# A change to a kernel

A Trainium2 kernel in raw Bass. Each change is traced through the code before it is run; then its result is given, and at the end why.

## The inputs

From the reference program:

~~~python
kernel_name = 'mk_perceiver_d1_seqx_r2_d7e19f'
~~~

The reference program's inputs, by name, type and shape:

~~~text
x: float32 [64, 32, 2048]
ctx_4096: float32 [64, 257, 2048]
L0_attn_Wq: float32 [2048, 64, 32]
L0_attn_bq: float32 [64, 32]
L0_attn_Wk: float32 [2048, 64, 1]
L0_attn_bk: float32 [64, 1]
L0_attn_Wv: float32 [2048, 64, 1]
L0_attn_bv: float32 [64, 1]
L0_ffn_weight_q3: int32 [131072, 32]
L0_ffn_weight_ranges: float16 [131072, 2]
L0_ffn_bias: float16 [2048]
~~~

## The kernel

This version passes the check below. Parts that the changes do not touch are left out, as marked.

~~~python
from contextlib import ExitStack
import concourse.bass as bass
from concourse import mybir
F32 = mybir.dt.float32
F16 = mybir.dt.float16
BF16 = mybir.dt.bfloat16
I32 = mybir.dt.int32
NS = 4
LEVELS = 7.0
ALU = mybir.AluOpType
ACT = mybir.ActivationFunctionType
AX = mybir.AxisListType
P = 128
EPS = 1e-5
LO = 2048.0
class Shared:
    def __init__(self, xa, x2, last, row_slots, xb, w_low_last, prod, w_high_last, keysT, w_high_2, xn1T, step_of, least_of, rng,
                 qkv, top, den, num, rden, o, q_rows, ranges, rng_loaded, rows_loaded, range_step, ranges_ready,
                 scaled, w_ready):
        self.xa, self.x2 = xa, x2
        self.last, self.row_slots = last, row_slots
        self.xb, self.w_low_last = xb, w_low_last
        self.prod, self.w_high_last = prod, w_high_last
        self.keysT, self.w_high_2 = keysT, w_high_2
        self.xn1T, self.step_of, self.least_of, self.rng = xn1T, step_of, least_of, rng
# ... lines 26 to 30 left out
def wait(eng, sem, value):
    if isinstance(value, int) and value <= 0:
        return
    eng.wait_ge(sem, value)
def pass_by(eng, passed):
    eng.sem_inc(passed, 1)
def at(eng, value):
    return value if isinstance(value, int) else eng.snap(value)
def late(i, turns):
    return not isinstance(i, int) or i >= turns
def chain(eng, sem, base):
    state = [0]
    def link(instruction):
        state[0] += 1
        instruction.then_inc(sem, 1)
        eng.wait_ge(sem, base + state[0])
    return link
def build(nc, x, ctx_kv, Wq, bq, Wk, bk, Wv, bv, q3, ranges, bias, out):
    B, Q, D = x.shape
    K = ctx_kv.shape[1]
    DH, H = Wq.shape[1], Wq.shape[2]
    NB = P // Q
    NT = B // NB
    DC = D // P
    KC = K // P
    DB = D // 512
    CPB = 512 // P
    NW = 3 * DH
    GROUP = q3.shape[1]
    G = D // GROUP
    assert K == KC * P + 1 and D == DH * H and NT % 2 == 0
    x_tok = x.rearrange("b q d -> (b q) d")
    out_tok = out.rearrange("b q d -> (b q) d")
    x2_dram = nc.dram_tensor("x2_scratch", (B * Q, D), F32).ap()
    with ExitStack() as ctx:
        def sb(name, shape, dt):
            return ctx.enter_context(nc.sbuf_tensor(name, shape, dt))
        def sem(name):
            return ctx.enter_context(nc.semaphore(name))
# ... lines 70 to 72 left out
        OT = D // P
        xa = sb("xa", [P, 2, D], F32)
        last = sb("last", [P, 2, D], F32)
        xb = sb("xb", [P, 2, D], F32)
        prod = sb("prod", [P, 2 * D], F32)
        xn1T = sb("xn1T", [P, DC, P], F32)
        keysT = sb("keysT", [P, 2 * D], F32)
        steps = xn1T[:].rearrange("p c n -> p (c n)")
        shared = Shared(
            xa=xa, x2=xa,
            last=last, row_slots=[last[:, n, :] for n in range(2)] + [keysT[:, n * D:(n + 1) * D] for n in range(2)],
            xb=xb, w_low_last=xb[:].rearrange("p a d -> p (a d)").bitcast(F16)
                               .rearrange("p (c n) -> p c n", n=512),
            prod=prod[:].rearrange("p (s q k) -> p s q k", s=NS, k=DH),
            w_high_last=prod[:].bitcast(F16).rearrange("p (c n) -> p c n", n=512),
            keysT=keysT[:], w_high_2=keysT[:].bitcast(F16).rearrange("p (c n) -> p c n", n=512),
            xn1T=xn1T,
# ... lines 90 to 106 left out
        attention(nc, ident, consts, consts_ready, x_tok, ctx_kv, Wq, bq, Wk, bk, Wv, bv, x2_dram, shared,
                  NT, NB, Q, D, DC, KC, DB, CPB, DH, H, NW, GROUP, G)
        feed_forward(nc, ident, consts, x2_dram, bias, out_tok, shared, NT, D, DC, DB, CPB, DH, H, GROUP, G)
EARLY_ROWS = 8
def row_slot(t):
    return t % 4 if t < EARLY_ROWS else t % 2
def rows_landed(t):
    return 16 * (t // 4 + 1 if t < EARLY_ROWS else (t - EARLY_ROWS) // 2 + EARLY_ROWS // 4 + 1)
def scale_rows(nc, dve, w, t, GROUP, G):
    rows = w.row_slots[row_slot(t)]
    dve.wait_ge(w.rows_loaded[row_slot(t)], rows_landed(t))
    nc.vector.tensor_tensor(rows.rearrange("p (g r) -> p g r", r=GROUP),
                            rows.bitcast(I32).rearrange("p (g r) -> p g r", r=GROUP),
                            w.step_of[:, t, :].unsqueeze(2).broadcast_to((P, G, GROUP)),
                            ALU.mult).then_inc(w.scaled, 1)
def add_least(nc, pool, w, t, GROUP, G):
    pool.wait_ge(w.scaled, t + 1)
    rows = w.row_slots[row_slot(t)].rearrange("p (g r) -> p g r", r=GROUP)
    nc.gpsimd.tensor_tensor(rows, rows, w.least_of[:, t, :].unsqueeze(2).broadcast_to((P, G, GROUP)),
                            ALU.add).then_inc(w.w_ready, 1)
def norm_factors(nc, pool, link, stats, factors, consts):
    v, y, a, r, nb = (factors[:, n:n + 1] for n in range(5))
    minus_half, eps, three_halves, minus_one = (consts[:, n:n + 1] for n in range(4))
    link(nc.gpsimd.tensor_tensor(v, stats[:, 1:2], eps, ALU.add))
    link(nc.gpsimd.tensor_tensor(y, v, minus_half, ALU.pow))
    link(nc.gpsimd.tensor_tensor(a, y, y, ALU.mult))
    link(nc.gpsimd.tensor_tensor(a, a, v, ALU.mult))
    link(nc.gpsimd.tensor_tensor(a, a, minus_half, ALU.mult))
    link(nc.gpsimd.tensor_tensor(a, a, three_halves, ALU.add))
    link(nc.gpsimd.tensor_tensor(r, y, a, ALU.mult))
    link(nc.gpsimd.tensor_tensor(a, stats[:, 0:1], r, ALU.mult))
    return nc.gpsimd.tensor_tensor(nb, a, minus_one, ALU.mult)
NORM_LINKS = 8
NORM_CONSTS = (-0.5, EPS, 1.5, -1.0)
CONSTS_READY = 6
def attention(nc, ident, consts, consts_ready, x_tok, ctx_kv, Wq, bq, Wk, bk, Wv, bv, x2_dram, shared,
              NT, NB, Q, D, DC, KC, DB, CPB, DH, H, NW, GROUP, G):
    SCALE = float(DH) ** -0.5
    DS = DH // NS
    K0 = KC * P
    WRING = 3
    XN2_PAIR = 4
    PROJECT_AT = 8
    PV_ORDER = tuple(range(1, DB)) + (0,)
    EXP_AFTER = (1, 3, 5, 7)
    W_EARLY = 3
    with ExitStack() as ctx:
        def sb(name, shape, dt=F32):
            return ctx.enter_context(nc.sbuf_tensor(name, shape, dt))
        def psum(name, shape):
            return ctx.enter_context(nc.psum_tensor(name, shape, F32))
        def sem(name):
            return ctx.enter_context(nc.semaphore(name))
        xa, xb, xn1T, last, prod = shared.xa, shared.xb, shared.xn1T, shared.last, shared.prod
        qkv, top, den, num, rden, o = shared.qkv, shared.top, shared.den, shared.num, shared.rden, shared.o
        keys = sb("keys", [P, DB + 1, NB, KC, 512])
        xn = sb("xn", [P, D])
        xn2T = sb("xn2T", [P, DC, P])
        keysT = shared.keysT.rearrange("p (r b k) -> p r b k", b=NB, k=K0)
        wqkv = sb("wqkv", [P, DC, NW])
        bias_qkv = sb("bias_qkv", [P, NW])
        wstage = [xb[:, 1, :]] + [prod[:, 2 * h:2 * h + 2].rearrange("p s q k -> p (s q k)")
                                         for h in range(2)]
        junk = sb("junk", [P, D], BF16)
        probs = sb("probs", [P, K0])
        probsT = sb("probsT", [P, KC, P])
        bn1 = sb("bn1", [P, DB, 6])
        bn2 = sb("bn2", [P, DB, 6])
        mv1 = sb("mv1", [P, 2])
        mv2 = sb("mv2", [P, 2])
        nf1 = sb("nf1", [P, 5])
        nf2 = sb("nf2", [P, 5])
        s_last = sb("s_last", [P, 2])
        row = sb("row", [P, 8])
        kext = sb("kext", [P, 2])
        qlow = sb("qlow", [P, DH])
        bank = [psum(f"bank{n}", [P, 512]) for n in range(4)]
        scores = psum("scores", [P, 512])
        pvb = [psum(f"pv{n}", [P, 512]) for n in range(2)]
        qkv_sums = psum("qkv_sums", [P, 512])
        x_loaded = [sem(f"x_loaded{n}") for n in range(2)]
        last_loaded = [sem(f"last_loaded{n}") for n in range(2)]
        keys_loaded = [sem(f"keys_loaded{n}") for n in range(DB + 1)]
        w_loaded = [sem(f"w_loaded{n}") for n in range(WRING)]
        small_loaded = sem("small_loaded")
        wkv_loaded = sem("wkv_loaded")
        w_summed = sem("w_summed")
        bank_full = [sem(f"bank_full{n}") for n in range(4)]
        bank_emptied = [sem(f"bank_emptied{n}") for n in range(4)]
# ... lines 196 to 199 left out
        probsT_read = sem("probsT_read")
        pv_filled = sem("pv_filled")
        pv_emptied = sem("pv_emptied")
        stats1_ready = sem("stats1_ready")
# ... lines 204 to 211 left out
        residual_ready = sem("residual_ready")
# ... lines 213 to 221 left out
        softmax_step = sem("softmax_step")
# ... lines 223 to 233 left out
        def xn1_use(i):
            return 1 if isinstance(i, int) and i == 0 else i * 10
        def pair_use(i, j):
            if isinstance(i, int) and i == 0:
                return j + 2
            return i * 10 + (j + 1 if j < XN2_PAIR else j + 2)
        def xn2_use(i):
            return i * 10 + (XN2_PAIR + 1) if not isinstance(i, int) or i < NT else i * 10
        def tiles(eng, tile):
            tile(0, 0)
            tile(1, 1)
            with eng.Fori(1, NT // 2 - 1) as j:
                tile(j * 2, 0)
                tile(j * 2 + 1, 1)
            tile(NT - 2, 0)
            tile(NT - 1, 1)
        def landed(i, p):
            return i * 8 + (16 - 8 * p)
        def slot(d, p):
            return DB if d == 0 and p == 1 else d
        def keys_landed(i, p, d):
            return landed(i, p) * NB if d == 0 else (i + 1) * (16 * NB)
        block = ctx.enter_context(nc.Block())
        @block.sync
        def _(sp):
            def load_x(i, p, freed=0):
                row0 = at(sp, i * P)
                wait(sp, residual_ready, freed)
                sp.dma_start(xa[:, p, :], x_tok[bass.ds(row0, P), :]).then_inc(x_loaded[p], 16)
            def load_last(i, p):
                batch = [at(sp, i * NB + b) for b in range(NB)]
                wait(sp, residual_ready, i - 1)
                for b in range(NB):
                    sp.dma_start(last[b * Q:(b + 1) * Q, p, :],
                                 ctx_kv[bass.ds(batch[b], 1), K0, :].broadcast_to((Q, D))
                                 ).then_inc(last_loaded[p], 16)
            def load_block(i, p, d, batch):
                for b in range(NB):
                    sp.dma_start(keys[:, slot(d, p), b],
                                 ctx_kv[bass.ds(batch[b], 1), 0:K0, d * 512:(d + 1) * 512]
                                 .rearrange("a (c p) n -> p (a c) n", p=P)
                                 ).then_inc(keys_loaded[slot(d, p)], 16)
            def load_first(i, p):
                batch = [at(sp, i * NB + b) for b in range(NB)]
                wait(sp, pv_filled, i * DB - DB)
                pass_by(sp, sp_passed)
                load_block(i, p, 0, batch)
            def load_others(i, p):
                batch = [at(sp, i * NB + b) for b in range(NB)]
                for n, d in enumerate(PV_ORDER[:-1]):
                    wait(sp, pv_filled, i * DB + (n + 1 - DB))
                    pass_by(sp, sp_passed)
                    load_block(i, p, d, batch)
            def store_x2(m, p):
                row0 = at(sp, m * P)
                wait(sp, x2_ready, m + 1)
                sp.dma_start(x2_dram[bass.ds(row0, P), :], xb[:, p, :]).then_inc(x2_stored[p], 16)
            load_x(0, 0)
            load_first(0, 0)
            load_others(0, 0)
            load_last(0, 0)
            load_x(1, 1)
            load_last(1, 1)
            load_first(1, 1)
            def tile(i, p):
                if late(i, 2):
                    store_x2(i - 2, p)
                if not isinstance(i, int) or i + 1 < NT:
                    load_others(i + 1, 1 - p)
                if not isinstance(i, int) or i + 2 < NT:
                    load_x(i + 2, p, freed=i + 1)
                    load_last(i + 2, p)
                    load_first(i + 2, p)
            tiles(sp, tile)
            sp.wait_ge(residual_ready, NT - 1)
            sp.dma_start(shared.rng, shared.ranges).then_inc(shared.rng_loaded, 16)
            sp.dma_start(last[:, 0, :].bitcast(I32), shared.q_rows[0]).then_inc(shared.rows_loaded[0], 16)
            sp.wait_ge(residual_ready, NT)
            sp.dma_start(last[:, 1, :].bitcast(I32), shared.q_rows[1]).then_inc(shared.rows_loaded[1], 16)
            sp.wait_ge(chunk_scored, NT * DC)
            for t in (2, 3):
                sp.dma_start(shared.row_slots[t].bitcast(I32), shared.q_rows[t]).then_inc(shared.rows_loaded[t], 16)
            for p in range(2):
                sp.wait_ge(x2_stored[p], 16 * (NT // 2 - 1))
        @block.tensor
        def _(pe):
            def turn(n, s, blocks):
                wait(pe, bank_emptied[s], n - 1)
                for j, block_in in enumerate(blocks):
                    mm = nc.tensor.transpose(bank[s][:, j * P:(j + 1) * P], block_in, ident[:])
                mm.then_inc(bank_full[s], 1)
            def turn_tokens(n, source):
                for u in range(4):
                    turn(n, u, [source[:, (4 * u + j) * P:(4 * u + j + 1) * P] for j in range(4)])
            def turn_chunk(i, p, c):
                block_slot = slot(c // CPB, p)
                if c % CPB == 0:
                    pe.wait_ge(keys_loaded[block_slot], keys_landed(i, p, c // CPB))
                for h in range(2):
                    turn(pair_use(i, c // 2), 2 * (c % 2) + h,
                         [keys[:, block_slot, 2 * h + b, kc, (c % CPB) * P:(c % CPB + 1) * P]
                          for b in range(2) for kc in range(KC)])
            def score_chunk(i, c):
                if c == 0:
                    wait(pe, probsT_read, i)
                if c % 4 == 0:
                    pe.wait_ge(bank_emptied[c // 4], xn1_use(i))
                for h in range(2):
                    pe.wait_ge(bank_emptied[2 * (c % 2) + h], pair_use(i, c // 2))
                for b in range(NB):
                    mm = nc.tensor.matmul(scores[b * Q:(b + 1) * Q, 0:K0], xn1T[:, c, b * Q:(b + 1) * Q],
                                          keysT[:, c % 4, b, :], start=(c == 0), stop=(c == DC - 1))
                mm.then_inc(chunk_scored, 1)
            def project(i):
                wait(pe, qkv_read, i - 1)
                for u in range(4):
                    pe.wait_ge(bank_emptied[u], xn2_use(i))
                for c in range(DC):
                    mm = nc.tensor.matmul(qkv_sums[:, 0:NW], xn2T[:, c, :], wqkv[:, c, :],
                                          start=(c == 0), stop=(c == DC - 1))
                mm.then_inc(qkv_done, 1)
            def turn_xn1(i):
                pe.wait_ge(xn1_ready, i + 1)
                turn_tokens(xn1_use(i), xn)
            def turn_ahead(i, p):
                turn_xn1(i)
                turn_chunk(i, p, 0)
                turn_chunk(i, p, 1)
            def tile(i, p):
                for c in range(DC):
                    if c + 2 < DC:
                        turn_chunk(i, p, c + 2)
                    if c + 2 == 2 * XN2_PAIR - 1 and late(i, 1):
                        pe.wait_ge(xn2_ready, i)
                        turn_tokens(xn2_use(i), xn)
                    if c == PROJECT_AT and late(i, 2):
                        project(i)
                    score_chunk(i, c)
                if isinstance(i, int) and i == 1:
                    pe.wait_ge(w_summed, DC)
                    pe.wait_ge(wkv_loaded, 32)
                    project(i)
                if not isinstance(i, int) or i + 1 < NT:
                    turn_ahead(i + 1, 1 - p)
                pe.wait_ge(probs_ready, (i + 1) * 2)
                for kc in range(KC):
                    mm = nc.tensor.transpose(scores[:, kc * P:(kc + 1) * P], probs[:, kc * P:(kc + 1) * P],
                                             ident[:])
                mm.then_inc(probsT_done, 1)
                pe.wait_ge(probsT_read, i + 1)
                for n, d in enumerate(PV_ORDER):
                    wait(pe, pv_emptied, i * DB + (n - 1))
                    for kc in range(KC):
                        for b in range(NB):
                            mm = nc.tensor.matmul(pvb[n % 2][b * Q:(b + 1) * Q, :],
                                                  probsT[:, kc, b * Q:(b + 1) * Q],
                                                  keys[:, slot(d, p), b, kc, :],
                                                  start=(kc == 0), stop=(kc == KC - 1))
                    mm.then_inc(pv_filled, 1)
            pe.wait_ge(consts_ready, CONSTS_READY)
            turn_ahead(0, 0)
            tiles(pe, tile)
            pe.wait_ge(xn2_ready, NT)
            turn_tokens(xn2_use(NT), xn)
            project(NT)
        @block.scalar
        def _(act):
            def empty(n, s, target):
                act.wait_ge(bank_full[s], n)
                nc.scalar.copy(target, bank[s][:]).then_inc(bank_emptied[s], 1)
            def empty_tokens(n, target):
                for u in range(4):
                    empty(n, u, target[:, 4 * u:4 * u + 4, :].rearrange("p c n -> p (c n)"))
            def exp_slice(m, s):
                act.wait_ge(prod_ready, m * NS + (s + 1))
                nc.scalar.activation(prod[:, s], prod[:, s], ACT.Exp, scale=SCALE).then_inc(exp_ready, 1)
            def empty_chunk(i, c):
                wait(act, chunk_scored, i * DC + (c - 3))
                for h in range(2):
                    empty(pair_use(i, c // 2), 2 * (c % 2) + h,
                          keysT[:, c % 4, 2 * h:2 * h + 2, :].rearrange("p b k -> p (b k)"))
            def tile(i, p):
                for c in range(DC):
                    if c >= 2:
                        empty_chunk(i, c)
                    if c == 2 * XN2_PAIR - 1 and late(i, 1):
                        empty_tokens(xn2_use(i), xn2T)
                    if c in EXP_AFTER and late(i, 2):
                        exp_slice(i - 2, EXP_AFTER.index(c))
                act.wait_ge(negmax_ready, i + 1)
                wait(act, probsT_done, i)
                nc.scalar.activation(probs[:], scores[:, 0:K0], ACT.Exp, bias=row[:, 1:2],
                                     accum_out=row[:, 2:3]).then_inc(probs_ready, 1)
                nc.scalar.activation(row[:, 3:4], s_last[:, p:p + 1], ACT.Exp, bias=row[:, 1:2]).then_inc(probs_ready, 1)
                if not isinstance(i, int) or i + 1 < NT:
                    empty_tokens(xn1_use(i + 1), xn1T)
                act.wait_ge(probsT_done, i + 1)
                nc.scalar.copy(probsT[:].rearrange("p c n -> p (c n)"), scores[:, 0:K0]).then_inc(probsT_read, 1)
                if not isinstance(i, int) or i + 1 < NT:
                    empty_chunk(i + 1, 0)
                    empty_chunk(i + 1, 1)
# ... lines 435 to 437 left out
            tiles(act, tile)
            for s in range(NS):
                exp_slice(NT - 2, s)
            empty_tokens(xn2_use(NT), xn2T)
        @block.vector
        def _(dve):
            def stats1(i, p):
                dve.wait_ge(x_loaded[p], landed(i, p))
                wait(dve, factors1_ready, i)
                for d in range(DB):
                    nc.vector.bn_stats(bn1[:, d], xa[:, p, d * 512:(d + 1) * 512]).then_inc(bn1_step, 1)
                dve.wait_ge(bn1_step, (i + 1) * DB)
                pass_by(dve, dve_passed)
                nc.vector.bn_aggr(mv1[:], bn1[:].rearrange("p d s -> p (d s)")).then_inc(stats1_ready, 1)
            def normalise(i, factors_ready, xn_ready, target, source, factors):
                dve.wait_ge(factors_ready, i + 1)
                nc.vector.tensor_scalar(target, source, factors[:, 3:4], factors[:, 4:5], ALU.mult,
                                        ALU.add).then_inc(xn_ready, 1)
            def qkv_out(i, p):
                q, k = qkv[:, p, 0:DH], qkv[:, p, DH:2 * DH]
                dve.wait_ge(qkv_done, i)
                nc.vector.tensor_tensor(qkv[:, p], qkv_sums[:, 0:NW], bias_qkv[:], ALU.add).then_inc(qkv_read, 1)
                dve.wait_ge(qkv_read, i)
                nc.vector.tensor_reduce(kext[:, 0:1], k, AX.X, ALU.max).then_inc(ext_step, 1)
                nc.vector.tensor_reduce(kext[:, 1:2], k, AX.X, ALU.min).then_inc(ext_step, 1)
                dve.wait_ge(ext_step, i * 2)
                nc.vector.tensor_scalar(qlow[:], q, kext[:, 1:2], None, ALU.mult).then_inc(top_step, 1)
                dve.wait_ge(top_step, i)
                nc.vector.scalar_tensor_tensor(top[:, p], q, kext[:, 0:1], qlow[:],
                                               ALU.mult, ALU.max).then_inc(top_ready, 1)
            def sum_probs(m, s):
                dve.wait_ge(exp_ready, m * NS + (s + 1))
                nc.vector.tensor_reduce(den[:, s * DS:(s + 1) * DS], prod[:, s], AX.X,
                                        ALU.add).then_inc(den_ready, 1)
            def sum_weighted(m, s):
                dve.wait_ge(weighted_ready, m * NS + (s + 1))
                nc.vector.tensor_reduce(num[:, s * DS:(s + 1) * DS], prod[:, s], AX.X,
                                        ALU.add).then_inc(num_ready, 1)
            def finish_self(m):
                dve.wait_ge(den_ready, m * NS + NS)
                nc.vector.reciprocal(rden[:], den[:]).then_inc(rden_step, 1)
                dve.wait_ge(rden_step, m + 1)
                dve.wait_ge(num_ready, m * NS + NS)
                nc.vector.tensor_tensor(o[:], num[:], rden[:], ALU.mult).then_inc(o_ready, 1)
            def sum_heads(c):
                dve.wait_ge(w_loaded[c % WRING], 16 * (c // WRING + 1))
                nc.vector.tensor_reduce(wqkv[:, c, 0:DH],
                                        wstage[c % WRING].rearrange("p (d h) -> p d h", h=H),
                                        AX.X, ALU.add).then_inc(w_summed, 1)
            def score_last(i, p):
                dve.wait_ge(last_loaded[p], i * (8 * NB) + (16 - 8 * p) * NB)
                dve.wait_ge(xn1_ready, i + 1)
                nc.vector.tensor_tensor_reduce(out=junk[:], in0=xn[:], in1=last[:, p, :], scale=1.0,
                                               scalar=0.0, op0=ALU.mult, op1=ALU.add,
                                               accum_out=s_last[:, p:p + 1]).then_inc(last_scored, 1)
            def tile(i, p):
                link = chain(dve, softmax_step, i * 4)
                more = not isinstance(i, int) or i + 1 < NT
                if isinstance(i, int) and i == 1:
                    for c in range(W_EARLY):
                        sum_heads(c)
                if late(i, 2):
                    sum_probs(i - 2, 0)
                    sum_probs(i - 2, 1)
                    sum_weighted(i - 2, 0)
                    sum_probs(i - 2, 2)
                    sum_weighted(i - 2, 1)
                    sum_probs(i - 2, 3)
                    sum_weighted(i - 2, 2)
                    sum_weighted(i - 2, 3)
                    finish_self(i - 2)
                if more:
                    stats1(i + 1, 1 - p)
                if late(i, 2):
                    qkv_out(i, 1 - p)
                if more:
                    dve.wait_ge(bank_full[3], xn2_use(i) if late(i, 1) else xn1_use(i))
                    dve.wait_ge(last_scored, i + 1)
                    normalise(i + 1, factors1_ready, xn1_ready, xn[:], xa[:, 1 - p, :], nf1)
                    if late(i, 1):
                        score_last(i + 1, 1 - p)
                if isinstance(i, int) and i == 1:
                    for c in range(W_EARLY, DC):
                        sum_heads(c)
                dve.wait_ge(chunk_scored, (i + 1) * DC)
                wait(dve, probs_ready, i * 2)
                link(nc.vector.tensor_reduce(row[:, 0:1], scores[:, 0:K0], AX.X, ALU.max))
                dve.wait_ge(last_scored, i + 1)
                nc.vector.tensor_scalar(row[:, 1:2], row[:, 0:1], s_last[:, p:p + 1], -1.0, ALU.max,
                                        ALU.mult).then_inc(negmax_ready, 1)
                dve.wait_ge(probs_ready, (i + 1) * 2)
                link(nc.vector.tensor_tensor(row[:, 4:5], row[:, 2:3], row[:, 3:4], ALU.add))
                link(nc.vector.reciprocal(row[:, 5:6], row[:, 4:5]))
                link(nc.vector.tensor_tensor(row[:, 6:7], row[:, 3:4], row[:, 5:6], ALU.mult))
                if late(i, 2):
                    dve.wait_ge(x2_stored[p], landed(i - 2, p))
                nc.vector.scalar_tensor_tensor(xb[:, p, :], last[:, p, :], row[:, 6:7], xa[:, p, :], ALU.mult,
                                               ALU.add).then_inc(residual_ready, 1)
                if isinstance(i, int) and i == 1:
                    qkv_out(i, 0)
                dve.wait_ge(residual_ready, i + 1)
                wait(dve, factors2_ready, i)
                for n, d in enumerate(PV_ORDER):
                    part = xb[:, p, d * 512:(d + 1) * 512]
                    dve.wait_ge(pv_filled, i * DB + (n + 1))
                    nc.vector.scalar_tensor_tensor(part, pvb[n % 2][:], row[:, 5:6], part, ALU.mult,
                                                   ALU.add).then_inc(pv_emptied, 1)
                    dve.wait_ge(pv_emptied, i * DB + (n + 1))
                    nc.vector.bn_stats(bn2[:, d], part).then_inc(bn2_step, 1)
                dve.wait_ge(bn2_step, (i + 1) * DB)
                pass_by(dve, dve_passed)
                nc.vector.bn_aggr(mv2[:], bn2[:].rearrange("p d s -> p (d s)")).then_inc(stats2_ready, 1)
                if isinstance(i, int) and i == NT - 1:
                    dve.wait_ge(shared.rng_loaded, 16)
                    nc.vector.tensor_tensor(shared.step_of, shared.rng[:, :, :, 1], shared.rng[:, :, :, 0],
                                            ALU.subtract).then_inc(shared.range_step, 1)
                    nc.vector.tensor_scalar(shared.least_of, shared.rng[:, :, :, 0], LO, None,
                                            ALU.mult).then_inc(shared.ranges_ready, 1)
                    dve.wait_ge(shared.range_step, 1)
                    nc.vector.tensor_scalar(shared.step_of, shared.step_of, LO / LEVELS, None,
                                            ALU.mult).then_inc(shared.ranges_ready, 1)
                if more:
                    dve.wait_ge(bank_full[3], xn1_use(i + 1))
                if isinstance(i, int) and i == 0:
                    score_last(1, 1)
                dve.wait_ge(last_scored, i + 2 if more else NT)
                normalise(i, factors2_ready, xn2_ready, xn[:], xb[:, p, :], nf2)
            stats1(0, 0)
            normalise(0, factors1_ready, xn1_ready, xn[:], xa[:, 0, :], nf1)
            score_last(0, 0)
            dve.wait_ge(small_loaded, 48)
            nc.vector.tensor_reduce(bias_qkv[:, 0:DH], xb[:, 0, :].rearrange("p (d h) -> p d h", h=H), AX.X,
                                    ALU.add).then_inc(bias_step, 1)
            dve.wait_ge(bias_step, 1)
            tiles(dve, tile)
            dve.wait_ge(shared.ranges_ready, 2)
            scale_rows(nc, dve, shared, 0, GROUP, G)
            for s in range(NS):
                sum_probs(NT - 2, s)
            scale_rows(nc, dve, shared, 1, GROUP, G)
            qkv_out(NT, 1)
        @block.gpsimd
        def _(pool):
            def factors(i, step, mv, nf, stats_ready, factors_ready, xn_ready):
                link = chain(pool, step, i * NORM_LINKS)
                pool.wait_ge(stats_ready, i + 1)
                wait(pool, xn_ready, i)
                norm_factors(nc, pool, link, mv, nf, consts).then_inc(factors_ready, 1)
            def product(m, p, s):
                n = m * NS + (s + 1)
                S = prod[:, s]
                nc.gpsimd.tensor_tensor(S, qkv[:, p, s * DS:(s + 1) * DS].unsqueeze(2).broadcast_to((P, DS, DH)),
                                        qkv[:, p, DH:2 * DH].unsqueeze(1).broadcast_to((P, DS, DH)),
                                        ALU.mult).then_inc(outer_step, 1)
                pool.wait_ge(outer_step, n)
                nc.gpsimd.tensor_tensor(S, S, top[:, p, s * DS:(s + 1) * DS].unsqueeze(2)
                                        .broadcast_to((P, DS, DH)), ALU.subtract).then_inc(prod_ready, 1)
            def weigh(m, p, s):
                pool.wait_ge(den_ready, m * NS + (s + 1))
                S = prod[:, s]
                nc.gpsimd.tensor_tensor(S, S, qkv[:, p, 2 * DH:3 * DH].unsqueeze(1).broadcast_to((P, DS, DH)),
                                        ALU.mult).then_inc(weighted_ready, 1)
            def products(m, p, slices):
                pool.wait_ge(top_ready, m + 1)
                for s in slices:
                    product(m, p, s)
            def add_self(m, p):
                pool.wait_ge(o_ready, m + 1)
                rows = xb[:, p, :].rearrange("p (d h) -> p d h", h=H)
                nc.gpsimd.tensor_tensor(rows, rows,
                                        o[:].unsqueeze(2).broadcast_to((P, DH, H)),
                                        ALU.add).then_inc(x2_ready, 1)
            def tile(i, p):
                for s in range(NS):
                    weigh(i - 2, p, s)
                add_self(i - 2, p)
                if not isinstance(i, int) or i + 1 < NT:
                    factors(i + 1, norm1_step, mv1, nf1, stats1_ready, factors1_ready, xn1_ready)
                products(i - 1, 1 - p, range(NS))
                factors(i, norm2_step, mv2, nf2, stats2_ready, factors2_ready, xn2_ready)
            nc.gpsimd.memset(ident[:], 0.0).then_inc(consts_ready, 1)
            for n, value in enumerate(NORM_CONSTS):
                nc.gpsimd.memset(consts[:, n:n + 1], value).then_inc(consts_ready, 1)
            pool.wait_ge(consts_ready, CONSTS_READY - 1)
            nc.gpsimd.affine_select(out=ident[:], in_=ident[:], compare_op=ALU.not_equal, fill=1.0, base=0,
                                    pattern=[[-1, P]], channel_multiplier=1).then_inc(consts_ready, 1)
            pool.dma_start(xb[:, 0, :], bq.rearrange("d h -> (d h)").unsqueeze(0).broadcast_to((P, DH * H))
                           ).then_inc(small_loaded, 16)
            pool.dma_start(bias_qkv[:, DH:2 * DH], bk.rearrange("d o -> o d").broadcast_to((P, DH))
                           ).then_inc(small_loaded, 16)
            pool.dma_start(bias_qkv[:, 2 * DH:3 * DH], bv.rearrange("d o -> o d").broadcast_to((P, DH))
                           ).then_inc(small_loaded, 16)
            def load_w(c):
                wait(pool, w_summed, c - WRING + 1)
                pool.dma_start(wstage[c % WRING], Wq[c * P:(c + 1) * P].rearrange("p d h -> p (d h)")
                               ).then_inc(w_loaded[c % WRING], 16)
            factors(0, norm1_step, mv1, nf1, stats1_ready, factors1_ready, xn1_ready)
            factors(1, norm1_step, mv1, nf1, stats1_ready, factors1_ready, xn1_ready)
            pool.dma_start(wqkv[:, :, DH:2 * DH], Wk.rearrange("(c p) d o -> p c (d o)", p=P)
                           ).then_inc(wkv_loaded, 16)
            pool.dma_start(wqkv[:, :, 2 * DH:3 * DH], Wv.rearrange("(c p) d o -> p c (d o)", p=P)
                           ).then_inc(wkv_loaded, 16)
            for c in range(WRING):
                load_w(c)
            factors(0, norm2_step, mv2, nf2, stats2_ready, factors2_ready, xn2_ready)
            factors(2, norm1_step, mv1, nf1, stats1_ready, factors1_ready, xn1_ready)
            for c in range(WRING, DC):
                load_w(c)
            products(0, 0, (0, 1))
            factors(1, norm2_step, mv2, nf2, stats2_ready, factors2_ready, xn2_ready)
            products(0, 0, (2, 3))
            with pool.Fori(1, NT // 2 - 1) as j:
                tile(j * 2, 0)
                tile(j * 2 + 1, 1)
            tile(NT - 2, 0)
            tile(NT - 1, 1)
            add_least(nc, pool, shared, 0, GROUP, G)
            for s in range(NS):
                weigh(NT - 2, 0, s)
def feed_forward(nc, ident, consts, x2_dram, bias, out_tok, shared, NT, D, DC, DB, CPB, DH, H, GROUP, G):
    SCALE = float(DH) ** -0.5
    DS = DH // NS
    SELF_ADDS = (5, 11)
    SELF_PRODUCTS = (5, 6, 7, 8)
    SELF_EXPS = (5, 6, 7, 8)
    SELF_SUMS = {5: (0,), 6: (1,), 7: (2,), 8: (3,), 10: (4, 5), 11: (6, 7)}
    SELF_WEIGHS = {9: (0, 1), 10: (2, 3)}
    SELF_FINISH = 11
    SELF_STORES = (7, 12)
    OT = D // P
    with ExitStack() as ctx:
        def sb(name, shape, dt=F32):
            return ctx.enter_context(nc.sbuf_tensor(name, shape, dt))
        def sem(name):
            return ctx.enter_context(nc.semaphore(name))
        w_high = [sb(f"w_high{d}", [P, DC, 512], F16)[:] for d in range(2)] + [shared.w_high_2, shared.w_high_last]
        w_low = [sb(f"w_low{d}", [P, DC, 512], F16)[:] for d in range(DB - 1)] + [shared.w_low_last]
        bias_row = sb("bias_row", [P, D], F16)
        xn3 = sb("xn3", [P, D])
        row_slots = shared.row_slots
        def x2(i, p):
            return shared.x2[:, p, :] if isinstance(i, int) and i < 2 else shared.last[:, p, :]
        xb, qkv, top, prod = shared.xb, shared.qkv, shared.top, shared.prod
        den, num, rden, o = shared.den, shared.num, shared.rden, shared.o
        x_high = sb("x_high", [P, 2, DC, P], F16)
        x_low = sb("x_low", [P, 2, DC, P], F16)
        x_small = sb("x_small", [P, 2, DC, P], F16)
        bn3 = sb("bn3", [P, DB, 6])
        mv3 = sb("mv3", [P, 2])
        nf3 = sb("nf3", [P, 5])
        bank = [ctx.enter_context(nc.psum_tensor(f"turned{n}", [P, 512], F32)) for n in range(4)]
        y = [ctx.enter_context(nc.psum_tensor(f"y{n}", [P, 512], F32)) for n in range(DB)]
# ... lines 690 to 718 left out
        TPB = CPB
        def tiles(eng, tile):
            with eng.Fori(1, NT // 2 - 1) as j:
                tile(j * 2, 0)
                tile(j * 2 + 1, 1)
            tile(NT - 2, 0)
            tile(NT - 1, 1)
        def more(i):
            return not isinstance(i, int) or i + 1 < NT
        def landed(i, p):
            return i * 8 + (16 - 8 * p)
        def rows_use(t):
            return t + 1 if t < TPB else t + 3
        def rows_beside(d, p):
            t = TPB * (d + 1) + 2 * p
            if d == DB - 1:
                return (), ()
            if d == 0:
                return ((t - 1,), (t, t + 1)) if p == 1 else ((), (t,))
            return (t,), (t + 1,)
        def token_use(i):
            return TPB + 1 + i if isinstance(i, int) and i < 2 else i + (OT + 1)
        block = ctx.enter_context(nc.Block())
        @block.sync
        def _(sp):
            def load_x2(i, p, freed=None):
                row0 = at(sp, i * P)
                if freed is not None:
                    sp.wait_ge(*freed)
                sp.dma_start(x2(i, p), x2_dram[bass.ds(row0, P), :]).then_inc(x2_loaded[p], 16)
            def store(i, p, count):
                row0 = at(sp, i * P)
                sp.wait_ge(y_emptied, count)
                sp.dma_start(out_tok[bass.ds(row0, P), :], x2(i, p)).then_inc(out_stored[p], 16)
            def load_rows(t):
                sp.wait_ge(turned_full[3], rows_use(t - (4 if t < EARLY_ROWS + 2 else 2)))
                sp.dma_start(row_slots[row_slot(t)].bitcast(I32), shared.q_rows[t]
                             ).then_inc(shared.rows_loaded[row_slot(t)], 16)
            def store_self(m, p):
                sp.wait_ge(self_added, p + 1)
                sp.dma_start(x2_dram[m * P:(m + 1) * P, :], xb[:, p, :]).then_inc(self_stored, 16)
            load_x2(0, 0)
            load_x2(1, 1)
# ... lines 762 to 771 left out
            def tile(i, p):
                if more(i):
                    load_x2(i + 1, 1 - p, freed=(out_stored[1 - p], landed(i - 1, 1 - p)))
                store(i, p, (i + 1) * DB)
# ... lines 776 to 778 left out
        @block.tensor
        def _(pe):
            def turn(n, s, blocks):
                wait(pe, turned_emptied[s], n - 1)
                for j, block_in in enumerate(blocks):
                    mm = nc.tensor.transpose(bank[s][:, j * P:(j + 1) * P], block_in, ident[:])
                mm.then_inc(turned_full[s], 1)
            def turn_tokens(i):
                pe.wait_ge(xn3_ready, i + 1)
                for u in range(4):
                    turn(token_use(i), u, [xn3[:, (4 * u + j) * P:(4 * u + j + 1) * P] for j in range(4)])
            def turn_rows(t):
                pe.wait_ge(shared.w_ready, t + 1)
                for u in range(4):
                    turn(rows_use(t), u, [row_slots[row_slot(t)][:, (4 * u + j) * P:(4 * u + j + 1) * P] for j in range(4)])
            def product(p, d, bank_of, filled, halfway=()):
                wait(pe, y_emptied, filled - (DB - 1))
                for c in range(DC):
                    if c == DC // 2:
                        for t in halfway:
                            turn_rows(t)
# ... lines 800 to 809 left out
            for d in range(DB):
                for u in range(4):
                    pe.wait_ge(turned_emptied[u], rows_use(TPB * (d + 1) - 1))
                for p in range(2):
                    pe.wait_ge(small_ready, p + 1)
                    product(p, d, (2 * d + p) % DB, 2 * d + p, halfway=rows_beside(d, p)[0])
                    if p == 0 and d in (0, DB - 1):
# ... lines 817 to 819 left out
            def tile(i, p):
                pe.wait_ge(small_ready, i + 1)
                for d in range(DB):
                    if d == 2 and more(i):
                        turn_tokens(i + 1)
                    product(p, d, d, i * DB + d)
            tiles(pe, tile)
        @block.scalar
        def _(act):
            def token_high(i, p):
                for u in range(4):
                    act.wait_ge(turned_full[u], token_use(i))
                    nc.scalar.copy(x_high[:, p, 4 * u:4 * u + 4, :].rearrange("p c n -> p (c n)"),
                                   bank[u][:]).then_inc(high_ready, 1)
            def rows_high(t):
                if t == OT - TPB:
                    act.wait_ge(self_totals, NS)
                for u in range(4):
                    act.wait_ge(turned_full[u], rows_use(t))
                    nc.scalar.activation(w_high[t // TPB][:, 4 * u:4 * u + 4, (t % TPB) * P:(t % TPB + 1) * P],
                                         bank[u][:].rearrange("p (c n) -> p c n", n=P), ACT.Copy,
                                         scale=1.0 / LO).then_inc(high_ready, 1)
# ... lines 842 to 845 left out
            for t in range(TPB, OT):
                rows_high(t)
                if t in SELF_EXPS:
                    s = SELF_EXPS.index(t)
                    act.wait_ge(self_products, s + 1)
                    nc.scalar.activation(prod[:, s], prod[:, s], ACT.Exp, scale=SCALE).then_inc(self_exps, 1)
            token_high(2, 0)
            def tile(i, p):
                if more(i):
                    token_high(i + 1, 1 - p)
            tiles(act, tile)
        @block.vector
        def _(dve):
            def stats(i, p):
                dve.wait_ge(x2_loaded[p], landed(i, p))
                wait(dve, factors3_ready, i)
                for d in range(DB):
                    nc.vector.bn_stats(bn3[:, d], x2(i, p)[:, d * 512:(d + 1) * 512]).then_inc(bn3_step, 1)
                dve.wait_ge(bn3_step, (i + 1) * DB)
                pass_by(dve, dve_passed3)
                nc.vector.bn_aggr(mv3[:], bn3[:].rearrange("p d s -> p (d s)")).then_inc(stats3_ready, 1)
            def normalise(i, p):
                dve.wait_ge(factors3_ready, i + 1)
                if late(i, 1):
                    dve.wait_ge(turned_full[3], token_use(i - 1) if isinstance(i, int) else i + OT)
                nc.vector.tensor_scalar(xn3[:], x2(i, p), nf3[:, 3:4], nf3[:, 4:5], ALU.mult,
                                        ALU.add).then_inc(xn3_ready, 1)
            def token_low(i, p):
                for u in range(4):
                    dve.wait_ge(high_ready, 4 * (token_use(i) - 1) + u + 1 if isinstance(i, int)
                                else i * 4 + (4 * OT + u + 1))
                    part = slice(4 * u, 4 * u + 4)
                    nc.vector.tensor_tensor(x_low[:, p, part, :].rearrange("p c n -> p (c n)"), bank[u][:],
                                            x_high[:, p, part, :].rearrange("p c n -> p (c n)"),
                                            ALU.subtract).then_inc(turned_emptied[u], 1)
                nc.vector.tensor_scalar(x_small[:, p], x_high[:, p], 1.0 / LO, None,
                                        ALU.mult).then_inc(small_ready, 1)
            def rows_low(t):
                if t == OT - TPB:
                    dve.wait_ge(self_stored, 32)
                for u in range(4):
                    part = (slice(None), slice(4 * u, 4 * u + 4), slice((t % TPB) * P, (t % TPB + 1) * P))
                    dve.wait_ge(high_ready, 4 * (rows_use(t) - 1) + u + 1)
                    nc.vector.scalar_tensor_tensor(w_low[t // TPB][part], w_high[t // TPB][part], -LO,
                                                   bank[u][:].rearrange("p (c n) -> p c n", n=P),
                                                   ALU.mult, ALU.add).then_inc(turned_emptied[u], 1)
            def add_residual(i, p, d, bank_of, filled):
                dve.wait_ge(y_filled, filled)
                part = x2(i, p)[:, d * 512:(d + 1) * 512]
                nc.vector.tensor_tensor(part, y[bank_of][:], part, ALU.add).then_inc(y_emptied, 1)
# ... lines 896 to 907 left out
            def sum_weighted_before(s):
                nc.vector.tensor_reduce(num[:, s * DS:(s + 1) * DS], prod[:, s], AX.X,
                                        ALU.add).then_inc(before_totals, 1)
            def finish_before():
                nc.vector.reciprocal(rden[:], den[:]).then_inc(before_rden, 1)
                dve.wait_ge(before_rden, 1)
                dve.wait_ge(before_totals, NS)
                nc.vector.tensor_tensor(o[:], num[:], rden[:], ALU.mult).then_inc(before_ready, 1)
            def finish_self():
                dve.wait_ge(before_ready, 1)
                dve.wait_ge(self_summed, NS)
                nc.vector.reciprocal(rden[:], den[:]).then_inc(self_rden, 1)
                dve.wait_ge(self_rden, 1)
                dve.wait_ge(self_totals, NS)
                dve.wait_ge(self_added, 1)
                nc.vector.tensor_tensor(o[:], num[:], rden[:], ALU.mult).then_inc(self_ready, 1)
# ... lines 924 to 958 left out
            def tile(i, p):
                if more(i):
                    stats(i + 1, 1 - p)
                    normalise(i + 1, 1 - p)
                dve.wait_ge(biased, i + 1)
                for d in range(DB):
                    if d == 2 and more(i):
                        token_low(i + 1, 1 - p)
                    add_residual(i, p, d, d, i * DB + (d + 1))
            tiles(dve, tile)
        @block.gpsimd
        def _(pool):
            def factors(i):
                link = chain(pool, norm3_step, i * NORM_LINKS)
                pool.wait_ge(stats3_ready, i + 1)
                wait(pool, xn3_ready, i)
                norm_factors(nc, pool, link, mv3, nf3, consts).then_inc(factors3_ready, 1)
            def add_bias(i, p):
                pool.wait_ge(xn3_ready, i + 1)
                nc.gpsimd.tensor_tensor(x2(i, p), x2(i, p), bias_row[:], ALU.add).then_inc(biased, 1)
            def add_self(p):
                rows = xb[:, p, :].rearrange("p (d h) -> p d h", h=H)
                nc.gpsimd.tensor_tensor(rows, rows, o[:].unsqueeze(2).broadcast_to((P, DH, H)),
                                        ALU.add).then_inc(self_added, 1)
            def product(s):
                S = prod[:, s]
                nc.gpsimd.tensor_tensor(S, qkv[:, 1, s * DS:(s + 1) * DS].unsqueeze(2).broadcast_to((P, DS, DH)),
                                        qkv[:, 1, DH:2 * DH].unsqueeze(1).broadcast_to((P, DS, DH)),
                                        ALU.mult).then_inc(self_step, 1)
                pool.wait_ge(self_step, s + 1)
                nc.gpsimd.tensor_tensor(S, S, top[:, 1, s * DS:(s + 1) * DS].unsqueeze(2)
                                        .broadcast_to((P, DS, DH)), ALU.subtract).then_inc(self_products, 1)
            def weigh(s):
                pool.wait_ge(self_summed, s + 1)
                S = prod[:, s]
                nc.gpsimd.tensor_tensor(S, S, qkv[:, 1, 2 * DH:3 * DH].unsqueeze(1).broadcast_to((P, DS, DH)),
                                        ALU.mult).then_inc(self_weighted, 1)
# ... lines 996 to 1019 left out
            def tile(i, p):
                if more(i):
                    factors(i + 1)
                    add_bias(i + 1, 1 - p)
            tiles(pool, tile)
_INS = ["x", "ctx_4096", "L0_attn_Wq", "L0_attn_bq", "L0_attn_Wk", "L0_attn_bk", "L0_attn_Wv", "L0_attn_bv",
        "L0_ffn_weight_q3", "L0_ffn_weight_ranges", "L0_ffn_bias"]
def kernel(**inputs):
# ... lines 1028 to 1032 left out
    for name in _INS:
        a = np.ascontiguousarray(inputs[name])
        arrays[name] = a
        args.append(nc.dram_tensor(name, a.shape, mybir.dt.from_np(a.dtype), kind="ExternalInput").ap())
    shape = arrays["x"].shape
    out = nc.dram_tensor("out", shape, F32, kind="ExternalOutput").ap()
# ... lines 1039 to 1041 left out
~~~

## The check

Each version is built for the chip and then run in the instruction-level simulator with its race detector on. The run must end, and the outputs must be finite and agree with the reference within bounds. A version can fail by a data race, a semaphore race, a deadlock, NaN or inf, wrong values, a read of memory that it has not written, or a refusal by the build. The simulator fills memory that was never written with NaN and refuses most reads of bytes that still belong to an earlier tile. The race detector takes semaphore waits and drains, with what follows from them, as order. Queue order serves between TensorE's matmuls and transposes, except in the row-tile case below; on another engine it does not order a compute instruction's write after an earlier compute instruction's read, whatever the distance. It also counts as data races, when nothing orders them, two engines on one PSUM bank and 32-partition quadrant, reads included; two matmuls from different row tiles of one tiling mode into one bank and quadrant; and two Pool instructions in which different Q7 cores both read or both write the same 16 partitions, the cores being counted from each operand's start partition. A wait on an engine's compute instruction covers its earlier compute instructions. Most reads of SBUF or PSUM bytes last written under another tensor's name are refused, padding included.

## Change 1, to the kernel above

~~~diff
--- before.py
+++ after.py
@@ -149,7 +149,7 @@
     PROJECT_AT = 8
     PV_ORDER = tuple(range(1, DB)) + (0,)
     EXP_AFTER = (1, 3, 5, 7)
-    W_EARLY = 3
+    W_EARLY, W_HALF = 3, 6
     with ExitStack() as ctx:
         def sb(name, shape, dt=F32):
             return ctx.enter_context(nc.sbuf_tensor(name, shape, dt))
@@ -303,6 +303,8 @@
                 if not isinstance(i, int) or i + 2 < NT:
                     load_x(i + 2, p, freed=i + 1)
                     load_last(i + 2, p)
+                    if isinstance(i, int) and i == 0:
+                        sp.wait_ge(w_summed, DC - WRING)
                     load_first(i + 2, p)
             tiles(sp, tile)
             sp.wait_ge(residual_ready, NT - 1)
@@ -369,11 +371,10 @@
                     if c == PROJECT_AT and late(i, 2):
                         project(i)
                     score_chunk(i, c)
-                if isinstance(i, int) and i == 1:
-                    pe.wait_ge(w_summed, DC)
-                    pe.wait_ge(wkv_loaded, 32)
-                    project(i)
-                if not isinstance(i, int) or i + 1 < NT:
+                second = isinstance(i, int) and i == 1
+                if second:
+                    turn_xn1(2)
+                elif not isinstance(i, int) or i + 1 < NT:
                     turn_ahead(i + 1, 1 - p)
                 pe.wait_ge(probs_ready, (i + 1) * 2)
                 for kc in range(KC):
@@ -390,6 +391,12 @@
                                                   keys[:, slot(d, p), b, kc, :],
                                                   start=(kc == 0), stop=(kc == KC - 1))
                     mm.then_inc(pv_filled, 1)
+                if second:
+                    pe.wait_ge(w_summed, DC)
+                    pe.wait_ge(wkv_loaded, 32)
+                    project(1)
+                    turn_chunk(2, 0, 0)
+                    turn_chunk(2, 0, 1)
             pe.wait_ge(consts_ready, CONSTS_READY)
             turn_ahead(0, 0)
             tiles(pe, tile)
@@ -517,7 +524,7 @@
                     if late(i, 1):
                         score_last(i + 1, 1 - p)
                 if isinstance(i, int) and i == 1:
-                    for c in range(W_EARLY, DC):
+                    for c in range(W_EARLY, W_HALF):
                         sum_heads(c)
                 dve.wait_ge(chunk_scored, (i + 1) * DC)
                 wait(dve, probs_ready, i * 2)
@@ -533,8 +540,6 @@
                     dve.wait_ge(x2_stored[p], landed(i - 2, p))
                 nc.vector.scalar_tensor_tensor(xb[:, p, :], last[:, p, :], row[:, 6:7], xa[:, p, :], ALU.mult,
                                                ALU.add).then_inc(residual_ready, 1)
-                if isinstance(i, int) and i == 1:
-                    qkv_out(i, 0)
                 dve.wait_ge(residual_ready, i + 1)
                 wait(dve, factors2_ready, i)
                 for n, d in enumerate(PV_ORDER):
@@ -547,6 +552,9 @@
                 dve.wait_ge(bn2_step, (i + 1) * DB)
                 pass_by(dve, dve_passed)
                 nc.vector.bn_aggr(mv2[:], bn2[:].rearrange("p d s -> p (d s)")).then_inc(stats2_ready, 1)
+                if isinstance(i, int) and i == 1:
+                    for c in range(W_HALF, DC):
+                        sum_heads(c)
                 if isinstance(i, int) and i == NT - 1:
                     dve.wait_ge(shared.rng_loaded, 16)
                     nc.vector.tensor_tensor(shared.step_of, shared.rng[:, :, :, 1], shared.rng[:, :, :, 0],
@@ -562,6 +570,8 @@
                     score_last(1, 1)
                 dve.wait_ge(last_scored, i + 2 if more else NT)
                 normalise(i, factors2_ready, xn2_ready, xn[:], xb[:, p, :], nf2)
+                if isinstance(i, int) and i == 1:
+                    qkv_out(i, 0)
             stats1(0, 0)
             normalise(0, factors1_ready, xn1_ready, xn[:], xa[:, 0, :], nf1)
             score_last(0, 0)
@@ -640,12 +650,13 @@
             for c in range(WRING):
                 load_w(c)
             factors(0, norm2_step, mv2, nf2, stats2_ready, factors2_ready, xn2_ready)
+            for c in range(W_EARLY, W_HALF):
+                load_w(c)
             factors(2, norm1_step, mv1, nf1, stats1_ready, factors1_ready, xn1_ready)
-            for c in range(WRING, DC):
+            for c in range(W_HALF, DC):
                 load_w(c)
-            products(0, 0, (0, 1))
             factors(1, norm2_step, mv2, nf2, stats2_ready, factors2_ready, xn2_ready)
-            products(0, 0, (2, 3))
+            products(0, 0, range(NS))
             with pool.Fori(1, NT // 2 - 1) as j:
                 tile(j * 2, 0)
                 tile(j * 2 + 1, 1)
~~~

### Trace

1. Hunks in order.
 - `W_EARLY, W_HALF = 3, 6`: a new constant that splits the head sums.
 - Sync engine: `sp.wait_ge(w_summed, DC - WRING)` in tile 0, between `load_last(2, 0)` and `load_first(2, 0)`; touches `keys` slot 0.
 - TensorE tile 1, before the PV products: `turn_ahead(2, 0)` becomes `turn_xn1(2)`, and `project(1)` leaves; touches banks 0-3.
 - TensorE tile 1, after PV: waits on `w_summed`, `wkv_loaded`, then `project(1)`, `turn_chunk(2, 0, 0)` and `turn_chunk(2, 0, 1)`; touches `qkv_sums`, banks 0-3.
 - VectorE tile 1, before the scores: `sum_heads` only for 3..5.
 - VectorE: `qkv_out(1, 0)` leaves its place after the residual.
 - VectorE: `sum_heads` for 6..15 after `bn_aggr(mv2)`; reads `wstage`, writes `wqkv`.
 - VectorE: `qkv_out(1, 0)` at the end of tile 1.
 - Pool: `load_w` 3..5 before `factors(2, norm1)`, 6..15 after it; `products(0, 0, ...)` becomes one call after `factors(1, norm2)`.

2. Sizes. `turn_tokens` covers 4*4 blocks of 128 columns, so D = 2048, DC = 16, DB = 4. WRING = 3, so the new Sync wait asks for `w_summed` >= 13, met when `sum_heads(12)` completes. Only `sum_heads` among the printed lines increments `w_summed`.

3. Can the Sync wait close a cycle? Before it, Sync has issued keys for tiles 0 and 1 (`load_first(1, 1)`, then `load_others(1, 1)` in tile 0), x for tile 2 and `load_last(2, 0)`. VectorE reaches `sum_heads(12)` in tile 1 after `stats1(2, 0)` (x of tile 2), `score_last(2, 0)` (the last row of tile 2) and the PV sums of tile 1 (keys of tile 1). All of these stand ahead of the wait. `load_first(2, 0)` feeds only `turn_chunk(2, 0, 0)`, which now stands after PV and after `project(1)`. No cycle here.

4. TensorE and ScalarE order in tile 1. TensorE: `turn_xn1(2)` on use 20, probability transposes, PV, `project(1)`, then the chunks on use `pair_use(2, 0)` = 21. ScalarE tile 1: `empty_tokens(xn1_use(2), xn1T)`, the `probsT` copy, then `empty_chunk(2, 0)` and `empty_chunk(2, 1)`. The bank order agrees, use 20 before 21. `project(1)` needs `bank_emptied[u]` >= `xn2_use(1)` = 15, which ScalarE supplied at c == 7 of tile 1. It also needs `w_summed` 16; VectorE gets there without needing `project(1)`, since `qkv_out(1, 0)` now comes last. That closes.

5. Does Pool stall? `load_w(3)`, `(4)`, `(5)` wait for `w_summed` 1, 2, 3, given by `sum_heads(0..2)` at the start of VectorE tile 1, before `stats1(2, 0)`. Then `factors(2, norm1)` gets its statistics. `load_w(6)`, `(7)`, `(8)` need 4, 5, 6, from `sum_heads(3..5)`. `load_w(9)` needs 7, thus `sum_heads(6)`, which follows `bn_aggr(mv2)` of tile 1. `load_w(15)` needs 13. None of these waits for `factors(1, norm2)`: VectorE consumes `factors2_ready` 2 only in `normalise(1, ...)`, after `sum_heads(15)`. The counts run through, so no deadlock.

6. Where do the late loads land? `wstage = [xb[:, 1, :]] + [prod[...] ...]`: slot 0 is the second half of `xb`, slots 1 and 2 are halves of `prod`. The diff leaves this line alone. So c = 0, 3, 6, 9, 12, 15 land in `xb[:, 1, :]`.

7. Who else uses `xb[:, 1, :]` in tile 1? Here p = 1. The residual is `nc.vector.scalar_tensor_tensor(xb[:, p, :], last[:, p, :], row[:, 6:7], xa[:, p, :], ...)`, then each PV part adds into `xb[:, 1, d*512:(d+1)*512]`, `bn_stats(bn2[:, d], part)` reads it, and `normalise(1, factors2_ready, ...)` reads it whole. Before the change, `sum_heads(15)` stood ahead of the residual on VectorE with its `w_loaded` wait, so the staging was over by then. That is no longer so.

8. Is `load_w(6)` ordered against the residual? Its only data guard is `wait(pool, w_summed, 4)`, met by `sum_heads(3)`, before the residual. On the VectorE side, the residual follows waits on `chunk_scored`, `probs_ready`, `last_scored`, `probs_ready` again and its own links; `late(1, 2)` is false, so no `x2_stored` wait either. No wait on `w_loaded[0]` for c = 6 comes before it: `sum_heads(6)` waits for 16*(2+1) = 48 only after `bn_aggr`. The sums before the residual wait for slot 0 at 16 and 32 only. Nothing found joins the DMA of c = 6 to the residual write, in either direction. Two writes of the same 8 KiB per partition are unordered, and the PV additions and `bn_stats` on those bytes are likewise unordered with this DMA. The Trainium skill's DMA page gives the full completion semaphore as the proof that data has landed; no one waits on it in time.

9. Does it repeat? `load_w(9)` waits for `w_summed` 7, after tile 1's statistics, and overwrites `xb[:, 1, :]` before `normalise(1, factors2_ready, ...)` reads it. Since `sum_heads(9)` waits for that DMA, this overwrite is ordered ahead of the read: c = 9, 12 and 15 destroy the x2 of tile 1 on every schedule. `normalise` would take weights, and `store_x2(1, 1)` would store them with `o` added. So even with a lucky landing of c = 6 the values would be wrong.

10. Slots 1 and 2 in `prod`: does moving `products(0, 0, ...)` matter? It waits for `top_ready` 1, which follows `qkv_out(1, 0)` after `sum_heads(15)` on VectorE, and through `project(1)` it rests on `w_summed` 16. The staging reads of `prod` are over; that closes.

11. `qkv_out(1, 0)` at the end waits for `qkv_done` 1, and in tile 2 `qkv_out(2, 1)` waits for 2; `project(2)` waits for `qkv_read` 1. Counts hold, and `qkv_sums` passes cleanly.

12. Weighing. The schedule of waits runs to its end, so a hang is unlikely. The first fault met is `load_w(6)` into `xb[:, 1, :]` against VectorE's residual, PV sums and statistics on the same bytes in tile 1, with no ordering wait. Wrong values from c = 9, 12, 15 follow later and only show in outputs. The forecast is a data race flagged by the detector.

Verdict before the run: it fails with a data race (chance of passing: 3 in 100).

### Result

The version failed with a data race.

~~~text
RaceCondition: Single-core race (core 0)
WRITE(xb) without proper synchronization with prior op WRITE(xb) that updates w_loaded0 to 48, but this WRITE only waited on w_loaded0 >= 32. The prior op is SDMA packets on SWDGE queue 0 (qPoolDynamic) engines 0,1,2,3,4,5,6,7,8,9,10,11,12,13,14,15 (#11 on engine 0).
Prior Instruction I-4325 :  PL DMACopy wait:S[w_summed]>=4 out=[dt.float32@xb_set+2048:[[4096, 128], [1, 2048]]] in=[dt.float32@L0_attn_Wq_set+1572864:[[2048, 128], [1, 2048]]] queue=qPoolDynamic mode=Copy oob_is_err=True cce_op=AluOpType.bypass single_packet=False ant_dge_precooked=False  update:S[w_loaded0]+=16
Current Instruction I-3709 : DVE TensorScalarPtr wait:S[softmax_step]>=8 out=[dt.float32@xb_set+2048:[[4096, 128], [1, 2048]]] in=[dt.float32@last_set+2048:[[4096, 128], [1, 2048]], dt.float32@row_set+6:[[8, 128], [1, 1]], dt.float32@xa_set+2048:[[4096, 128], [1, 2048]]] op0=AluOpType.mult reverse0=False op1=AluOpType.add reverse1=False apply_transpose=False is_tensor_scalar_addr=False is_scalar_tensor_tensor=True is_tensor_tensor_scan=False negate_second_output=False  update:S[residual_ready]++1
~~~

## Trying a fix

Steps 6 to 9 already found this fault: I-4325 is `load_w(6)` into `xb[:, 1, :]`, issued at `w_summed` >= 4 and raising `w_loaded0` to 48; I-3709 is tile 1's residual, which had observed only 32. Late staging needs other bytes, and `keys` slot 0 is idle then.

~~~diff
--- before.py
+++ after.py
@@ -168,4 +168,8 @@
         wstage = [xb[:, 1, :]] + [prod[:, 2 * h:2 * h + 2].rearrange("p s q k -> p (s q k)")
                                          for h in range(2)]
+        def staged(c):
+            if c >= W_HALF and c % WRING == 0:
+                return keys[:, 0, 0:NB // 2].rearrange("p b c n -> p (b c n)")
+            return wstage[c % WRING]
         junk = sb("junk", [P, D], BF16)
         probs = sb("probs", [P, K0])
@@ -305,5 +309,5 @@
                     load_last(i + 2, p)
                     if isinstance(i, int) and i == 0:
-                        sp.wait_ge(w_summed, DC - WRING)
+                        sp.wait_ge(w_summed, DC)
                     load_first(i + 2, p)
             tiles(sp, tile)
@@ -490,5 +494,5 @@
                 dve.wait_ge(w_loaded[c % WRING], 16 * (c // WRING + 1))
                 nc.vector.tensor_reduce(wqkv[:, c, 0:DH],
-                                        wstage[c % WRING].rearrange("p (d h) -> p d h", h=H),
+                                        staged(c).rearrange("p (d h) -> p d h", h=H),
                                         AX.X, ALU.add).then_inc(w_summed, 1)
             def score_last(i, p):
@@ -640,5 +644,5 @@
             def load_w(c):
                 wait(pool, w_summed, c - WRING + 1)
-                pool.dma_start(wstage[c % WRING], Wq[c * P:(c + 1) * P].rearrange("p d h -> p (d h)")
+                pool.dma_start(staged(c), Wq[c * P:(c + 1) * P].rearrange("p d h -> p (d h)")
                                ).then_inc(w_loaded[c % WRING], 16)
             factors(0, norm1_step, mv1, nf1, stats1_ready, factors1_ready, xn1_ready)
~~~

Loads 6, 9, 12 and 15 leave `xb`. `load_w(6)` follows `sum_heads(3)`, which follows VectorE's wait for `pv_filled` 4, the last read of `keys` slot 0 in tile 0. Half that slot holds 2 * 2 * 512 = 2048 floats. Sync refills it only at `w_summed` 16, after `sum_heads(15)`. The later wait could close a cycle, but tile 1 needs nothing behind it. Left-out lines and a hidden second fault remain the risk. Chance of passing: 86 in 100.

The patched version passed the check.

The run confirms that moving loads 6, 9, 12 and 15 to `keys[:, 0, 0:NB // 2]` clears the race; the patched version was not run on a chip. The patch cures the fault. "tile 1 needs nothing behind it" is false of TensorE: its tile 1 ends in `turn_chunk(2, 0, 0)`, which needs `load_first(2, 0)`, though after its wait for `w_summed`. Given up: Sync's later loads wait for three more sums. No run tested `DC` alone.

## Why change 1 failed

A DMA's write is ordered before another engine's write of the same bytes if a wait for the full completion count of that load comes before the second write, on the writer itself or on an engine whose progress the writer then waits for; the Trainium skill's DMA page gives that semaphore as the order to rely on, and here neither such a wait nor anything else ordered `load_w(6)` before tile 1's residual. Before the change, `sum_heads(15)`, with its wait for 96 on slot 0, stood ahead of tile 1's residual on VectorE. A chip would be harmed (not run).

The trace in hindsight. Step 8 decided it. Step 3 is false in "feeds only `turn_chunk(2, 0, 0)`": slot 0 serves chunks 0 to 3 of tile 2 and the d = 0 PV product; no cycle follows, since all of these come after `project(1)`. Step 5 is false in "only in `normalise(1, ...)`": tile 2's `wait(dve, factors2_ready, i)` also asks for 2, later. The result confirms the race. Step 9's certain overwrite follows from the code but no run shows it; the patched version does not have it, since only c = 0 and c = 3 are still staged in `xb`, and both are summed before the residual.

To carry over. When sums that drain a staging ring are moved past a write to a buffer that the ring borrows, list which slots alias that buffer. For each load into such a slot, check that its full completion is waited on and the sum that reads it is complete before the write, directly or through another engine, or that the load is issued only after a wait that covers the buffer's last use.
